# A change to a kernel

A Trainium2 kernel in raw Bass. Each change is traced through the code before it is run; then its result is given, and at the end why.

## The inputs

From the reference program:

~~~python
kernel_name = 'mk_rec_standalone_d1_rec_r8_85f9b7'
~~~

The reference program's inputs, by name, type and shape:

~~~text
r_sequence_ids: int32 [2048, 200]
r_retrieved_indices: int32 [2048, 50]
L0_rec_item_embeddings: float32 [12500, 512]
L0_rec_W_rec: float32 [512, 512]
L0_rec_b_rec: float32 [512]
L0_rec_gate_W: float32 [512, 1024]
L0_rec_gate_b: float32 [512]
L0_rec_proj_W: float32 [12500, 512]
L0_rec_proj_b: float32 [12500]
~~~

## The kernel

This version passes the check below. Parts that the changes do not touch are left out, as marked.

~~~python
import itertools
from collections import deque
from contextlib import ExitStack
import concourse.bass as bass
from concourse import mybir
F32 = mybir.dt.float32
F16 = mybir.dt.float16
I32 = mybir.dt.int32
U8 = mybir.dt.uint8
ALU = mybir.AluOpType
ACT = mybir.ActivationFunctionType
AX = mybir.AxisListType
P = 128
G = 512
KH = 4
H = 512
QUAD = 4
UNIT = 8
RING = 6
STAGE = 3
CVT = 3
SLOT = 2
GROUPS = 7
LANES = 2
LANE = 4
SUMMED = 4
NORM = 14
NORM_CHUNKS = 7
ROWS = 4
ROW_SLOTS = 3
BANKS = 5
COUNT_BANKS = 3
ABSENT = 512.0
F16_TOP = 14
EXP_BIAS = 127
USER, TURN, GATE = range(3)
FIRST_TURN = [(kind, m) for kind in (TURN, USER, GATE) for m in range(KH)]
FIRST_USER = [(kind, m) for kind in (USER, TURN, GATE) for m in range(KH)]
ORDER = {0: FIRST_TURN, 1: FIRST_USER, 2: FIRST_USER, 3: FIRST_USER}
PASS = {
    0: dict(pool=10, pieces=(6, 7, 8, 9, 12, 13, 14, 15, 21, 22, 23, 24), square=16, sum=17, high=19, low=19, diff=20,
            mix=26, fsum=28, flow=29),
    1: dict(pool=33, pieces=(35, 36, 36, 37, 38, 38, 39, 39, 46, 46, None, None), square=40, sum=41, high=42, low=42,
            diff=43),
}
LOGITS = {
    1: dict(pieces=(None,) * 10 + (0, 0), mix=0, fsum=4, flow=5),
    2: dict(pool=108, pieces=(110, 112, 114, 116, 124, 125, 126, 127, 139, 141, 143, 145), square=129, sum=131, high=132,
            low=134, diff=136, mix=147, fsum=152, flow=154),
    3: dict(pool=172, pieces=(174, 176, 178, 180, 256, 257, 258, 259, 269, 271, 273, 275), square=261, sum=263, high=264,
            low=266, diff=268, mix=277, fsum=283, flow=285),
}
WEIGHTS = dict(sum=1, high=(3, 3, 4), low=(3, 3, 4))
STRIPS = dict(square=(34, 36), sum=(36, 38), high=(38, 41), low=(41, 44))
ADDS_PASS = (0, 28, 56, 114)
ADDS_END = 246
class Plan:
    def __init__(self, seq_len, top_k, users, items, hidden):
        self.seq_len, self.top_k = seq_len, top_k
        self.users, self.items, self.hidden = users, items, hidden
        self.low_seq = seq_len - P
        self.chunks = -(-items // P)
        self.pairs = self.chunks // 2
        self.groups = users // G
        self.blocks = users // P
        self.quads = G // QUAD
        self.units = G // UNIT
        self.width = next(n for n in range(512, 0, -1) if items % n == 0)
        self.strips = items // self.width
        self.rounds = top_k // SLOT
        self.copies = 32
        assert self.chunks == 2 * self.pairs == NORM * NORM_CHUNKS and hidden == H
        assert self.groups == 4 and self.rounds * SLOT == top_k
        assert self.items + self.copies - 1 <= self.chunks * P
        self.place_batches()
    def quads_by(self, i, half=1):
        return max(0, min(self.quads, (2 * i + half - 5) * self.quads // 90))
    def units_by(self, i):
        return min(self.units, self.quads_by(i + 1) // 2 + 1)
    def place_batches(self):
# ... lines 81 to 84 left out
        lane = LANE // SLOT
        free = deque((group, None) for group in range(LANES * lane, GROUPS))
        free += [(group, ("lane", 1)) for group in range(lane, LANES * lane)]
        free.append((GROUPS, ("low",)))
        late = deque()
        uses = [0] * (GROUPS + 4)
# ... lines 91 to 113 left out
def pooling_program(nc, pl, ids, ret_ids, emb, w_rec_t, b_rec, w_gate_t, b_gate, proj_t, proj_b,
                    emb_parts, pool_dram, ret_dram, out):
    NQ, NP, NG, NB, K = pl.chunks, pl.pairs, pl.groups, pl.blocks, pl.top_k
    NS, W = pl.strips, pl.width
    GROUP_BLOCKS = G // P
    TURNS = 3 * NS
    STEPS = [(t, half * GROUP_BLOCKS + j) for half in range(2) for t in range(2) for j in range(GROUP_BLOCKS)]
    STEPS += [(t, j) for t in range(2, TURNS) for j in range(2 * GROUP_BLOCKS if t < NS else GROUP_BLOCKS)]
    LAST = len(STEPS)
    def ended(t):
        return 1 + max(n for n, (turn, j) in enumerate(STEPS) if turn <= t)
    strip_steps = {"square": {9: 2}, "sum": {10: 2}, "high": {12: 2}, "low": {12: 2}}
    for t in range(3, TURNS):
        begun = STEPS.index((t - 1, 0))
        if t < NS:
            strip_steps["square"][begun] = t
            strip_steps["sum"][begun + 2] = t
        strip_steps["high"][begun + (3 if t <= NS else 0)] = t
        strip_steps["low"][begun + (4 if t <= NS else 1)] = t
    def group_of_step(t, j):
        return j // GROUP_BLOCKS if t < NS else t // NS + 1
    with ExitStack() as scope:
        def sem(name):
            return scope.enter_context(nc.semaphore(name))
        def sb(name, shape, dt):
            return scope.enter_context(nc.sbuf_tensor(name, shape, dt))
# ... lines 140 to 146 left out
        recip = sb("recip", [P, G], F32)
# ... lines 148 to 155 left out
        small = sb("small", [P, 4], F32)
# ... lines 157 to 165 left out
        def part_of(tile, at, bytes_, dt):
            return tile[:, at:at + bytes_].bitcast(dt)
# ... lines 168 to 214 left out
        SW = KH * W
# ... lines 216 to 233 left out
        pooled_ps = scope.enter_context(nc.psum_tensor("pooled_ps", [P, KH, 512], F32))
        count_ps = scope.enter_context(nc.psum_tensor("count_ps", [P, COUNT_BANKS, 512], F32))
        spare_ps = scope.enter_context(nc.psum_tensor("spare_ps", [P, 512], F32))
# ... lines 237 to 251 left out
        present_counted = sem("present_counted")
        recip_made = sem("recip_made")
        early_in = [sem(f"early_in{s}") for s in range(STAGE)]
        stage_in = [sem(f"stage_in{s}") for s in range(STAGE)]
# ... lines 256 to 308 left out
        def wait_pair(eng, p):
            g, i = divmod(p, NP)
            if i == NP - 1:
                eng.wait_ge(pooled_done, KH * (g + 1))
            else:
                eng.wait_ge(pair_pooled, g * (NP - 1) + i + 1)
        def staged(i):
            if STAGE <= i < 2 * STAGE:
                return early_stage[:, i - STAGE]
            return stage[:, i % STAGE]
        def staged_in(i):
            if STAGE <= i < 2 * STAGE:
                return early_in[i - STAGE], 16
            return stage_in[i % STAGE], 16 * (1 if i < STAGE else i // STAGE)
        def ring_loads(p):
            return sum(1 for q in range(NP, p + 1) if q % RING == p % RING)
        def wait_ret_stored(eng, block):
            if block < SUMMED:
                eng.wait_ge(lane_stored[block], 16)
            else:
                eng.wait_ge(ret_stored[block % 2], 16 * ((block - SUMMED) // 2 + 1))
        def lane_landed(block, a):
            turns = 1 if block < LANES else block - LANES + 2
            return 16 * turns * len(range(a, K, LANE))
        def adds_by_pass(g, i):
            if g <= 0:
                return 0
            return ADDS_PASS[g - 1] + min(ADDS_PASS[g] - ADDS_PASS[g - 1], (i + 1) * (ADDS_PASS[g] - ADDS_PASS[g - 1]) // 47)
        def products(places, at):
            cost = {USER: 3 * KH, TURN: KH, GATE: 6 * KH}
            return sum(cost[ORDER[g][piece][0]] for g, place in places.items() for piece in range(12)
                       if "pieces" in place and place["pieces"][piece] == at)
        pass_work = list(itertools.accumulate(16 + products(PASS, i) for i in range(NP)))
        block_work = list(itertools.accumulate(3 * KH + products(LOGITS, n) for n in range(ADDS_END + 1)))
        def adds_in_last(i):
            first, last = ADDS_PASS[NG - 2:NG]
            return first + (last - first) * pass_work[i] // pass_work[-1]
        def adds_by_block(n):
            first, last = ADDS_PASS[NG - 1], len(pl.adds)
            return first if n < 0 else first + (last - first) * block_work[min(n, ADDS_END)] // block_work[-1]
        parts = emb_parts.rearrange("p (c t h) -> p c t h", t=2, h=H)
        table = emb.rearrange("p (c h) -> p c h", h=H)
        proj = proj_t.rearrange("(k p) i -> p k i", p=P)
        block0 = scope.enter_context(nc.Block())
        @block0.sync
        def _(sp):
            def load_ids(g):
                if g > 0:
                    sp.wait_ge(ids_ready, g)
                sp.dma_start(raw, ids[:, g]).then_inc(ids_in, 16)
            def load_stage(i):
                sp.dma_start(staged(i), table[:, 2 * i:2 * i + 2]).then_inc(staged_in(i)[0], 16)
            def store_parts(i):
                sp.wait_ge(low_made, i + 1)
                sp.dma_start(parts[:, 2 * i:2 * i + 2], ring_v[:, i % RING]).then_inc(ring_stored[i % RING], 16)
            def load_parts(p):
                i = p % NP
                wait_pair(sp, p - RING)
                if p - RING < NP:
                    sp.wait_ge(ring_stored[p % RING], 16 * ((p - RING) // RING + 1))
                sp.wait_ge(ring_stored[i % RING], 16 * (i // RING + 1))
                sp.dma_start(ring_v[:, p % RING], parts[:, 2 * i:2 * i + 2]).then_inc(ring_in[p % RING], 16)
            def store_pool(g):
                sp.wait_ge(pooled_moved, KH * (g + 1))
                sp.dma_start(pool_dram[g], pool_out).then_inc(pool_stored, 16)
            def load_pool(g):
                sp.wait_ge(pool_stored, 16 * (g + 1))
                if g > 0:
                    sp.wait_ge(fused_low, g)
                else:
                    sp.wait_ge(weight_low, 3)
                sp.dma_start(pool_t, pool_dram[g]).then_inc(pool_in, 16)
            def load_strip(t):
                c = t % NS
                if t >= 2:
                    sp.wait_ge(strip_low, t - 1)
                sp.dma_start(strip[:, t % 2], proj[:, :, c * W:(c + 1) * W]).then_inc(strip_in[t % 2], 16)
            def load_bias(t):
                c = t % NS
                if t >= 2:
                    sp.wait_ge(logits_moved, ended(t - 2))
                sp.dma_start(bias[:, t % 2], proj_b.rearrange("(a n) -> a n", a=1)[:, c * W:(c + 1) * W]
                             .broadcast_to((P, W))).then_inc(bias_in[t % 2], 16)
# ... lines 392 to 412 left out
            for g in range(1, NG):
                for i in range(NP):
                    load_parts(g * NP + i)
                    if i == 12:
                        store_pool(g - 1)
                    if i == 20 and g == 1:
                        load_ids(3)
                    if g == NG - 2:
                        if i == 38:
                            sp.wait_ge(cvt_made, g * NP + 32)
                            sp.dma_start(raw_gate, w_gate_t.rearrange("(k p) n -> p k n", p=P)).then_inc(gate_in, 16)
                        if i == 46:
                            sp.wait_ge(cvt_made, g * NP + 40)
                            sp.dma_start(raw_rec, w_rec_t.rearrange("(k p) n -> p k n", p=P)).then_inc(rec_in, 16)
                    if g == NG - 1:
                        if i == 10:
                            load_pool(0)
                        if i == 36:
                            load_pool(1)
                        if i == 34:
                            sp.wait_ge(cvt_made, (NG - 1) * NP + strip_pairs)
                            load_strip(0)
                            load_strip(1)
            sp.wait_ge(cvt_made, (NG - 1) * NP + bias_pairs)
            load_bias(0)
            store_pool(NG - 1)
            for t in range(TURNS):
                if t + 2 < TURNS:
                    load_strip(t + 2)
                if t == 4:
                    load_pool(2)
                if t == 20:
                    load_pool(3)
# ... lines 446 to 448 left out
        def _(pool):
            source = emb.rearrange("p (c h) -> (p c) h", h=H)
            def column(block, n):
                return bass.IndirectOffsetOnAxis(ret_rows[:, block * K + n:block * K + n + 1], 0)
            def gather_batch(block, r):
                group = pl.group_of[block, r]
                event = pl.freed_by[block, r]
                if event is not None:
                    kind = event[0]
                    if kind == "low":
                        pool.wait_ge(low_made, NP)
                    elif kind == "cvt":
# ... lines 461 to 465 left out
                for a in range(SLOT):
                    pool.indirect_dma_start(slots[group][:, a], None, source, column(block, r * SLOT + a))\
                        .then_inc(gather_in[group], 16)
            def store_ret(block):
                pool.wait_ge(ret_made, block - SUMMED + 1)
                pool.dma_start(ret_dram[:, block], slots[pl.group_of[block, 0]][:, 0]).then_inc(ret_stored[block % 2], 16)
            def store_lane(block):
                pool.wait_ge(lane_made, block + 1)
                pool.dma_start(ret_dram[:, block], gathered[:, block % LANES * LANE if block < LANES else 0])\
                    .then_inc(lane_stored[block], 16)
            def gather_lane(block, turn):
                lane = block if block < LANES else 0
                for n in range(turn * LANE, min(turn * LANE + LANE, K)):
                    a = n % LANE
                    to, landed = gathered[:, lane * LANE + a], sum_in[lane][a]
                    if turn == 0:
                        pool.indirect_dma_start(to, None, source, column(block, n)).then_inc(landed, 16)
                    else:
                        pool.wait_ge(landed, lane_landed(block, a) - 16 * len(range(a, K, LANE)) + 16 * turn)
                        pool.indirect_dma_start(to, None, source, column(block, n), compute_op=ALU.add).then_inc(landed, 16)
            pool.iota(columns_i, [[1, P]], base=0, channel_multiplier=0)
            pool.iota(last_row_i, [[0, 1]], base=0, channel_multiplier=1)
# ... lines 488 to 504 left out
            def load_ret(g):
                assert stored >= 4 * g + 4
                for block in range(4 * g, 4 * g + 4):
                    wait_ret_stored(pool, block)
                if g == 0:
                    pool.wait_ge(quad_counted, NG * pl.quads)
                else:
                    pool.wait_ge(gate_used, g)
                pool.dma_start(ret_raw, ret_dram[:, 4 * g:4 * g + 4]).then_inc(raw_in, 16)
            stored = SUMMED
            for index, (block, r) in enumerate(pl.batches):
# ... lines 516 to 537 left out
                event = pl.freed_by[block, r]
                if event is not None and event[0] == "add":
                    while stored < NB and event[1] > pl.last_add[stored]:
                        store_ret(stored)
# ... lines 542 to 548 left out
        def _(dve):
            def prepare_ids(g):
                dve.drain()
                dve.wait_ge(ids_in, 16 * (g + 1))
                dve.tensor_scalar(chunk_of, raw, -1.0, None, ALU.add)
                dve.tensor_scalar(chunk_key, raw, 0.0, ABSENT, ALU.is_equal, ALU.mult)
                if g > 0:
                    dve.wait_ge(present_counted, g)
                dve.tensor_scalar(present[:], raw, 0.0, None, ALU.not_equal)
                dve.drain()
                dve.tensor_scalar(clamped, chunk_of, 0.0, float(pl.items - 1), ALU.max, ALU.min)
                dve.drain()
                dve.tensor_scalar(raw, clamped, P - 1, None, ALU.bitwise_and)
                dve.tensor_scalar(clamped, clamped, 7, None, ALU.logical_shift_right)
                dve.drain()
                dve.tensor_tensor(row_key, raw, chunk_key, ALU.add)
# ... lines 565 to 567 left out
            def make_hots(n):
                u = n % pl.units
                if n >= 2:
                    dve.wait_ge(quad_counted, 2 * (n - 1))
                rk = row_key[:, u * 16:u * 16 + 16].rearrange("p (k a v) -> p k a v", a=1, v=2)
                ck = chunk_key[:, u * 16:u * 16 + 16].rearrange("p (k a v) -> p k a v", a=1, v=2)
                cols = pair_columns[:].rearrange("p (a c) v -> p a c v", a=1)
                dve.tensor_tensor(row_hots[:, n % 2], cols.broadcast_to((P, 8, P, 2)),
                                  rk.broadcast_to((P, 8, P, 2)), ALU.is_equal)
                dve.tensor_tensor(chunk_hots[:, n % 2], cols[:, :, 0:NQ].broadcast_to((P, 8, NQ, 2)),
                                  ck.broadcast_to((P, 8, NQ, 2)), ALU.is_equal).then_inc(hots_made, 1)
            def split_low(i):
                dve.wait_ge(high_made, i + 1)
                dve.scalar_tensor_tensor(ring_v[:, i % RING, :, 1, :], staged(i), small[:, 1:2],
                                         ring_v[:, i % RING, :, 0, :], ALU.mult, ALU.subtract).then_inc(low_made, 1)
            def make_recip(g):
                dve.wait_ge(present_counted, g + 1)
                dve.drain()
                dve.tensor_scalar(recip[:], spare_ps[:], 1.0, None, ALU.max)
                dve.drain()
                dve.reciprocal(recip[:], recip[:])
                dve.drain()
                dve.tensor_scalar(recip[:], recip[:], small[:, 2:3], None, ALU.mult)
                dve.drain().then_inc(recip_made, 1)
            def move_pooled(g):
                if g > 0:
                    dve.wait_ge(pool_stored, 16 * g)
                for m in range(KH):
                    dve.wait_ge(pooled_done, KH * g + m + 1)
                    dve.tensor_tensor(pool_out[:, m], pooled_ps[:, m], recip[:], ALU.mult).then_inc(pooled_moved, 1)
            def finish_lane(block):
                at = (block if block < LANES else 0) * LANE
                for a in range(LANE):
                    dve.wait_ge(sum_in[at // LANE][a], lane_landed(block, a))
                dve.tensor_tensor(gathered[:, at:at + 2], gathered[:, at:at + 2], gathered[:, at + 2:at + 4], ALU.add)
                dve.drain()
                dve.tensor_tensor(gathered[:, at], gathered[:, at], gathered[:, at + 1], ALU.add).then_inc(lane_made, 1)
            def add_batch(k):
                block, r = pl.adds[k]
                total, more = pl.group_of[block, 0], pl.group_of[block, r]
                if r == 1:
                    dve.wait_ge(gather_in[total], 16 * SLOT * pl.landed[block, 0])
                dve.wait_ge(gather_in[more], 16 * SLOT * pl.landed[block, r])
                dve.drain()
                dve.tensor_tensor(slots[total], slots[total], slots[more], ALU.add).then_inc(added, 1)
                if r == pl.rounds - 1:
                    dve.drain()
                    dve.tensor_tensor(slots[total][:, 0], slots[total][:, 0], slots[total][:, 1], ALU.add)\
                        .then_inc(ret_made, 1)
            def users_over_rows(g):
                dve.wait_ge(dense_moved, 12 * g + 8)
                dve.drain()
                dve.tensor_tensor(user_t, user_t, ret_t, ALU.subtract)
            def mix(g, part):
                dve.drain()
                if part == 0:
                    dve.wait_ge(dense_moved, 12 * (g + 1))
                    dve.tensor_tensor(user_t, user_t, gate_t, ALU.mult)
                    dve.drain().then_inc(gate_used, 1)
                else:
                    dve.tensor_tensor(user_t, user_t, ret_t, ALU.add).then_inc(fused_made, 1)
            def scale_fused(g):
                dve.wait_ge(fused_summed, g + 1)
                dve.drain()
                scale_from_squares(dve, spare_ps[:, 4 + g:5 + g], expo[:], fused_scale[:, g:g + 1],
                                   fused_unscale[:, g:g + 1])
                dve.drain().then_inc(fused_scaled, 1)
            def fused_part(g, part):
                return fused[g // 2][:, part, :, (g % 2) * G:(g % 2 + 1) * G]
            def low_fused(g):
                dve.wait_ge(fused_high, g + 1)
                dve.scalar_tensor_tensor(fused_part(g, 1), user_t, fused_scale[:, g:g + 1], fused_part(g, 0),
                                         ALU.mult, ALU.subtract).then_inc(fused_low, 1)
            def scale_strip(c):
                dve.wait_ge(strip_summed, c + 1)
                dve.drain()
                scale_from_squares(dve, spare_ps[:, c % 2:c % 2 + 1], expo[:], strip_scale[:, c:c + 1],
                                   strip_unscale[:, c:c + 1])
                dve.drain().then_inc(strip_scaled, 1)
            def low_strip(t):
                c = t % NS
                dve.wait_ge(strip_high, t + 1)
                dve.scalar_tensor_tensor(strip_parts[:, t % 2, 1], strip[:, t % 2], strip_scale[:, c:c + 1],
                                         strip_parts[:, t % 2, 0], ALU.mult, ALU.subtract).then_inc(strip_low, 1)
            def scale_out(t, groups=None):
                c = t % NS
                first, last = groups or ((0, 2) if t < NS else (t // NS + 1, t // NS + 2))
                at = first if t < NS else 0
                dve.drain()
                dve.tensor_scalar(out_scale[:, t % 2, at:at + last - first], fused_unscale[:, first:last],
                                  strip_unscale[:, c:c + 1], None, ALU.mult)
            def scale_weights():
                dve.wait_ge(weight_summed, 1)
                for w in range(2):
                    dve.drain()
                    scale_from_squares(dve, spare_ps[:, 8 + w:9 + w], expo[:], weight_scale[:, w:w + 1],
                                       weight_unscale[:, w:w + 1])
                dve.drain()
                dve.tensor_scalar(user_unscale, weight_unscale[:, 0:1], small[:, 2:3], None, ALU.mult)
                dve.drain().then_inc(weight_scaled, 1)
            def low_weight(w):
                scale = weight_scale[:, 0:1] if w == 0 else weight_scale[:, 1:2]
                dve.wait_ge(weight_high, w + 1)
                dve.scalar_tensor_tensor(weight_parts[w][:, 1], weight_raws[w], scale, weight_parts[w][:, 0],
                                         ALU.mult, ALU.subtract).then_inc(weight_low, 1)
            def low_pool(g):
                dve.wait_ge(pool_high, g + 1)
                dve.scalar_tensor_tensor(pool_parts[:, 1], pool_t, small[:, 1:2], pool_parts[:, 0],
                                         ALU.mult, ALU.subtract).then_inc(pool_low, 1)
            def scale_both(g):
                dve.wait_ge(both_summed, g + 1)
                dve.drain()
                scale_from_squares(dve, spare_ps[:, 10 + g:11 + g], expo[:], both_scale[:, g:g + 1],
                                   gate_unscale[:, g:g + 1])
                dve.drain()
                dve.tensor_scalar(gate_unscale[:, g:g + 1], gate_unscale[:, g:g + 1], weight_unscale[:, 1:2], None, ALU.mult)
                dve.drain().then_inc(both_scaled, 1)
            def low_both(g, part):
                if part == 0:
                    dve.wait_ge(both_high, 2 * g + 1)
                    dve.scalar_tensor_tensor(user_parts[:, 1], user_t, both_scale[:, g:g + 1], user_parts[:, 0],
                                             ALU.mult, ALU.subtract).then_inc(both_low, 1)
                else:
                    dve.wait_ge(both_high, 2 * g + 2)
                    for half in range(2):
                        at = slice(half * KH // 2, (half + 1) * KH // 2)
                        dve.scalar_tensor_tensor(ret_low[half], ret_t[:, at], both_scale[:, g:g + 1], ret_high[:, at],
                                                 ALU.mult, ALU.subtract).then_inc(both_low, 1)
            def dense_step(at, places):
                if places is PASS:
                    if WEIGHTS["sum"] == at:
                        scale_weights()
                    for w in range(3):
                        if WEIGHTS["low"][w] == at:
                            low_weight(w)
                for g, place in places.items():
                    if place.get("pool") == at:
                        low_pool(g)
                    if place.get("sum") == at:
                        scale_both(g)
                    apart = 1 if g > 1 else 0
                    for part in range(2):
                        if "low" in place and place["low"] + apart * part == at:
                            low_both(g, part)
                    if place.get("diff") == at:
                        users_over_rows(g)
                    for part in range(2):
                        if "mix" in place and place["mix"] + apart * part == at:
                            mix(g, part)
                    if place.get("fsum") == at:
                        scale_fused(g)
                    if place.get("flow") == at:
                        low_fused(g)
            dve.wait_ge(columns_made, 1)
            dve.tensor_copy(pair_columns[:], columns_i.rearrange("p (c a) -> p c a", a=1).broadcast_to((P, P, 2)))
            dve.tensor_scalar(last_row_i, last_row_i, pl.copies - 1, None, ALU.bitwise_and)
            dve.drain()
            dve.tensor_scalar(last_row, last_row_i, float(pl.items - 1), None, ALU.add)
            prepare_ids(0)
            make_hots(0)
            make_hots(1)
            def make_ret_rows(first, last):
                at = slice(first * K, last * K)
                dve.tensor_scalar(wrapped[:, at], ret_rows[:, at], 0.0, float(pl.items), ALU.is_lt, ALU.mult)
                dve.drain()
                dve.tensor_tensor(wrapped[:, at], wrapped[:, at], ret_rows[:, at], ALU.add)
                dve.drain()
                dve.tensor_scalar(ret_rows[:, at], wrapped[:, at], 0.0, last_row, ALU.max, ALU.min)
                dve.drain()
                dve.tensor_scalar(chunk_i[:, at], ret_rows[:, at], 7, None, ALU.logical_shift_right)
                dve.drain()
                dve.tensor_scalar(ret_rows[:, at], ret_rows[:, at], P - 1, None, ALU.bitwise_and)
                dve.drain()
                dve.scalar_tensor_tensor(ret_rows[:, at], ret_rows[:, at], float(NQ), chunk_i[:, at], ALU.mult, ALU.add)
                dve.drain().then_inc(ret_rows_made, 1)
            dve.wait_ge(ret_ids_in, 16)
            make_ret_rows(0, LANES)
            for n in range(2, pl.units):
                make_hots(n)
                if n == 57:
                    dve.wait_ge(norm_summed, 1)
                    dve.tensor_reduce(small[:, 0:1], pooled_ps[:, 0, 0:NORM], AX.X, ALU.add)
                    dve.drain()
                    scale_from_squares(dve, small[:, 0:1], expo[:], small[:, 1:2], small[:, 2:3])
                    dve.drain().then_inc(scale_made, 1)
            split_low(0)
            split_low(1)
            split_low(2)
            prepare_ids(1)
            split_low(3)
            make_hots(pl.units)
            make_hots(pl.units + 1)
            for g in range(NG):
                if g == NG - 1:
                    move_pooled(g - 1)
                    make_recip(g)
                made = 2
                for i in range(NP):
                    if g < NG - 1 and i == 8:
                        make_recip(g)
                    if g == 0 and i == 10:
                        make_ret_rows(LANES, NB)
                    if g == 0 and i in (42, 44):
                        finish_lane((i - 42) // 2)
                    if g in (1, 2) and i == 44:
                        finish_lane(g + 1)
                    if g + 1 < NG:
                        while made < pl.units_by(i):
                            make_hots((g + 1) * pl.units + made)
                            made += 1
                    if g == 0 and 0 < i < NP - 3:
                        split_low(i + 3)
                    if g == NG - 1 and i > 0:
                        wait_pair(dve, g * NP + i - 1)
                    if g == NG - 1:
                        dense_step(i, PASS)
                        for c in range(2):
                            if STRIPS["sum"][c] == i:
                                scale_strip(c)
                            if STRIPS["low"][c] == i:
                                low_strip(c)
                        for k in range(adds_in_last(i - 1) if i > 0 else ADDS_PASS[NG - 2], adds_in_last(i)):
                            add_batch(k)
                    else:
                        for k in range(adds_by_pass(g, i - 1) if i > 0 else adds_by_pass(g - 1, NP - 1), adds_by_pass(g, i)):
                            add_batch(k)
                if g + 2 < NG:
                    move_pooled(g)
                    prepare_ids(g + 2)
                    make_hots((g + 2) * pl.units)
                    make_hots((g + 2) * pl.units + 1)
            move_pooled(NG - 1)
            dve.drain()
            scale_out(0, (0, 1))
            scale_out(1, (0, 1))
            dve.drain()
            for n, (t, j) in enumerate(STEPS):
                r, v = divmod(n, ROWS)
                if v == 0 and r >= ROW_SLOTS:
                    dve.wait_ge(rows_stored[r % ROW_SLOTS], 16 * (r // ROW_SLOTS))
                if j == 0:
                    dve.wait_ge(bias_in[t % 2], 16 * (t // 2 + 1))
                dve.wait_ge(logits_made, n + 1)
                dve.scalar_tensor_tensor(rows[:, r % ROW_SLOTS, v], logit_ps[n % BANKS][:, 0:W],
                                         out_scale[:, t % 2, j // GROUP_BLOCKS:j // GROUP_BLOCKS + 1], bias[:, t % 2],
                                         ALU.mult, ALU.add).then_inc(logits_moved, 1)
                if n in strip_steps["sum"]:
                    scale_strip(strip_steps["sum"][n])
                if n in strip_steps["low"]:
                    made = strip_steps["low"][n]
                    low_strip(made)
                    if made % NS > 0:
                        scale_out(made)
                        dve.drain()
                dense_step(n, LOGITS)
                if n == LOGITS[1]["flow"]:
                    scale_out(0, (1, 2))
                    scale_out(1, (1, 2))
                    dve.drain()
                for k in range(adds_by_block(n - 1), adds_by_block(n)):
                    add_batch(k)
                if t + 1 in (NS, 2 * NS) and n + 1 == ended(t):
                    dve.drain()
                    scale_out(t + 1)
                    dve.drain()
        @block0.scalar
        def _(act):
            def move_quad(q):
                g, k = divmod(q, pl.quads)
                act.wait_ge(quad_counted, q + 1)
                act.activation(counts_v[:, g % 2, :, k * QUAD:(k + 1) * QUAD],
                               count_ps[:, q % COUNT_BANKS, 0:QUAD * NQ].rearrange("p (u c) -> p c u", u=QUAD),
                               ACT.Copy).then_inc(quad_moved, 1)
            def square_norm(n):
                act.wait_ge(norm_in[n % 3], 16 * (n // 3 + 1))
                act.activation(norm_stage[:, n % 3], norm_stage[:, n % 3], ACT.Square, accum_out=norm[:, n:n + 1])\
                    .then_inc(norm_squared, 1)
            def split_high(i):
                act.wait_ge(*staged_in(i))
                if i >= RING:
                    wait_pair(act, i - RING)
                    act.wait_ge(ring_stored[i % RING], 16 * (i // RING))
                act.activation(ring_v[:, i % RING, :, 0, :], staged(i), ACT.Copy, scale=small[:, 1:2])\
                    .then_inc(high_made, 1)
            def widen(p):
                g, i = divmod(p, NP)
                if i == 0:
                    act.wait_ge(quad_moved, (g + 1) * pl.quads)
                if p >= CVT:
                    wait_pair(act, p - CVT)
                act.activation(cvt[:, p % CVT], counts_v[:, g % 2, 2 * i:2 * i + 2], ACT.Copy).then_inc(cvt_made, 1)
            def square_weight(w):
                act.wait_ge((rec_in, gate_in, gate_in)[w], 16)
                act.wait_ge(cvt_made, (NG - 2) * NP + 8)
                if w != 1:
                    act.wait_ge(weight_squared, 1 if w == 2 else 2)
                act.activation(weight_junk, weight_raws[w], ACT.Square, accum_out=weight_sq[:, w:w + 1])\
                    .then_inc(weight_squared, 1)
            def high_weight(w):
                act.wait_ge(weight_scaled, 1)
                if w == 2:
                    act.wait_ge(weight_low, 2)
                scale = weight_scale[:, 0:1] if w == 0 else weight_scale[:, 1:2]
                act.activation(weight_parts[w][:, 0], weight_raws[w], ACT.Copy, scale=scale).then_inc(weight_high, 1)
            def high_pool(g):
                act.wait_ge(pool_in, 16 * (g + 1))
                if g == 0:
                    act.wait_ge(weight_low, 3)
                act.activation(pool_parts[:, 0], pool_t, ACT.Copy, scale=small[:, 1:2]).then_inc(pool_high, 1)
            def move_dense(g, s):
                z = 12 * g + s
# ... lines 879 to 897 left out
            def square_both(g):
                act.wait_ge(dense_moved, 12 * g + 8)
                act.activation(user_junk, user_t, ACT.Square, accum_out=both_sq[:, 2 * g:2 * g + 1])
                act.activation(ret_junk, ret_t, ACT.Square, accum_out=both_sq[:, 2 * g + 1:2 * g + 2])\
                    .then_inc(both_squared, 1)
            def high_both(g):
                act.wait_ge(both_scaled, g + 1)
                act.activation(user_parts[:, 0], user_t, ACT.Copy, scale=both_scale[:, g:g + 1]).then_inc(both_high, 1)
                act.activation(ret_high, ret_t, ACT.Copy, scale=both_scale[:, g:g + 1]).then_inc(both_high, 1)
            def square_fused(g):
                act.wait_ge(fused_made, g + 1)
                act.activation(ret_t, user_t, ACT.Square, accum_out=fused_sq[:, g:g + 1]).then_inc(fused_squared, 1)
            def high_fused(g):
# ... lines 911 to 917 left out
                act.activation(fused[g // 2][:, 0, :, (g % 2) * G:(g % 2 + 1) * G], user_t, ACT.Copy,
                               scale=fused_scale[:, g:g + 1]).then_inc(fused_high, 1)
            def dense_step(at, places):
                if places is PASS:
                    for w in range(3):
                        if WEIGHTS["high"][w] == at:
                            high_weight(w)
                for g, place in places.items():
                    if place.get("pool") == at:
                        high_pool(g)
                    for piece in range(12):
                        if "pieces" in place and place["pieces"][piece] == at:
                            move_dense(g, piece)
                    if place.get("square") == at:
                        square_both(g)
                    if place.get("high") == at:
                        high_both(g)
                    if "mix" in place and place["mix"] + (1 if g > 1 else 0) == at:
                        square_fused(g)
                    if place.get("fsum") == at:
                        high_fused(g)
            def square_strip(c):
                act.wait_ge(strip_in[c % 2], 16 * (c // 2 + 1))
                if c > 2:
                    act.wait_ge(logits_made, ended(c - 2))
                junk = strip2_junk if c == 2 else square_junk[:, c % 2]
                act.activation(junk, strip[:, c % 2], ACT.Square, accum_out=strip_sq[:, c:c + 1])\
                    .then_inc(strip_squared, 1)
            def high_strip(t):
                c = t % NS
                act.wait_ge(strip_in[t % 2], 16 * (t // 2 + 1))
                act.wait_ge(strip_scaled, c + 1)
                if t >= 2:
                    act.wait_ge(logits_made, ended(t - 2))
                act.activation(strip_parts[:, t % 2, 0], strip[:, t % 2], ACT.Copy, scale=strip_scale[:, c:c + 1])\
                    .then_inc(strip_high, 1)
            def store_rows(r):
                t, j = STEPS[r * ROWS]
                c = t % NS
                first = group_of_step(t, j) * GROUP_BLOCKS
                act.wait_ge(logits_moved, ROWS * (r + 1))
                act.dma_start(out.rearrange("(b p) i -> p b i", p=P)[:, first:first + ROWS, c * W:(c + 1) * W],
                             rows[:, r % ROW_SLOTS]).then_inc(rows_stored[r % ROW_SLOTS], 16)
            def store_last_rows(v):
                act.wait_ge(logits_moved, LAST - ROWS + v + 1)
                act.dma_start(out.rearrange("(b p) i -> p b i", p=P)[:, pl.blocks - ROWS + v, (NS - 1) * W:],
                             rows[:, (LAST // ROWS - 1) % ROW_SLOTS, v]).then_inc(last_stored, 16)
# ... lines 965 to 1019 left out
        def _(pe):
            def count_present(g):
                pe.wait_ge(ids_ready, g + 1)
                if g > 0:
                    pe.wait_ge(recip_made, g)
                asked = present[:].rearrange("p (k t v) -> p k t v", t=2, v=2)
                for part in range(2):
                    last = pe.matmul(spare_ps[:].rearrange("p (k v) -> p k v", v=2), ones_h[:], asked[:, :, part, :],
                                     start=(part == 0), stop=(part == 1))
                last.then_inc(present_counted, 1)
            def count_quad(q):
# ... lines 1031 to 1041 left out
                last.then_inc(quad_counted, 1)
            def pool_half(g, i, half):
                p = g * NP + i
                if half == 0:
# ... lines 1046 to 1060 left out
                if i < NP - 1 and half == 1:
                    last.then_inc(pair_pooled, 1)
            def split_products(to, weights, high, low, m, first, last):
                for k in range(KH):
                    for at, (w, x) in enumerate(((0, high[k]), (0, low[k]), (1, high[k]))):
                        done = pe.matmul(to, weights[:, w, k, m * P:(m + 1) * P], x,
                                         start=(first and k == 0 and at == 0), stop=(last and k == KH - 1 and at == 2))
                return done
            def dense_piece(g, s):
# ... lines 1070 to 1083 left out
                else:
                    pe.wait_ge(both_low, 3 * g + 3)
                    high, low = ([user_parts[:, t, k] for k in range(KH)] for t in range(2))
                    split_products(to, w_gate[:, :, 0:KH], high, low, m, True, False)
                    high, low = [ret_high[:, k] for k in range(KH)], [ret_low[k // 2][:, k % 2] for k in range(KH)]
                    last = split_products(to, w_gate[:, :, KH:2 * KH], high, low, m, False, True)
                last.then_inc(dense_made, 1)
            sums_made = {"weight": 0, "both": 0, "fused": 0, "strip": 0}
            def wait_sums_read(kind):
                pe.wait_ge(recip_made, NG)
                if sums_made["weight"] > 0:
                    pe.wait_ge(weight_scaled, sums_made["weight"])
# ... lines 1096 to 1102 left out
            def sum_weights():
                wait_sums_read("weight")
                pe.wait_ge(weight_squared, 3)
                pe.matmul(spare_ps[:, 8:9], ones_f[:], weight_sq[:, 0:1], start=True, stop=True)
                pe.matmul(spare_ps[:, 9:10], ones_f[:], weight_sq[:, 1:2], start=True, stop=False)
                pe.matmul(spare_ps[:, 9:10], ones_f[:], weight_sq[:, 2:3], start=False, stop=True)\
                    .then_inc(weight_summed, 1)
            def sum_both(g):
                wait_sums_read("both")
                pe.wait_ge(both_squared, g + 1)
                pe.matmul(spare_ps[:, 10 + g:11 + g], ones_f[:], both_sq[:, 2 * g:2 * g + 1], start=True, stop=False)
                pe.matmul(spare_ps[:, 10 + g:11 + g], ones_f[:], both_sq[:, 2 * g + 1:2 * g + 2], start=False, stop=True)\
                    .then_inc(both_summed, 1)
            def sum_fused(g):
                wait_sums_read("fused")
                pe.wait_ge(fused_squared, g + 1)
                pe.matmul(spare_ps[:, 4 + g:5 + g], ones_f[:], fused_sq[:, g:g + 1], start=True, stop=True)\
                    .then_inc(fused_summed, 1)
            def dense_step(at, places):
                if places is PASS and WEIGHTS["sum"] == at:
                    sum_weights()
                for g, place in places.items():
                    for piece in range(12):
                        if "pieces" in place and place["pieces"][piece] == at:
                            dense_piece(g, piece)
                    if place.get("sum") == at:
                        sum_both(g)
                    if place.get("fsum") == at:
                        sum_fused(g)
            def sum_strip(c):
                wait_sums_read("strip")
                pe.wait_ge(strip_squared, c + 1)
                pe.matmul(spare_ps[:, c % 2:c % 2 + 1], ones_f[:], strip_sq[:, c:c + 1], start=True, stop=True)\
                    .then_inc(strip_summed, 1)
            def make_logits(n):
# ... lines 1138 to 1152 left out
                                         start=(k == 0 and at == 0), stop=(k == KH - 1 and at == 2))
                last.then_inc(logits_made, 1)
            pe.wait_ge(consts_made, 1)
            count_present(0)
            for q in range(pl.quads):
                count_quad(q)
                if q == 108:
                    pe.wait_ge(norm_squared, NORM)
                    pe.matmul(pooled_ps[:, 0, 0:NORM], ones_f[:], norm[:], start=True, stop=True)\
                        .then_inc(norm_summed, 1)
            for g in range(NG):
                counted = 0
                for i in range(NP):
                    if g == 0 and i == 0:
                        pe.wait_ge(scale_made, 1)
                    if g + 1 < NG and i == 10:
                        count_present(g + 1)
                    for half in range(2):
                        while g + 1 < NG and counted < pl.quads_by(i, half):
                            count_quad((g + 1) * pl.quads + counted)
                            counted += 1
                        pool_half(g, i, half)
                    if g == NG - 1:
                        dense_step(i, PASS)
                        for c in range(2):
                            if STRIPS["sum"][c] == i:
                                sum_strip(c)
            for n, (t, j) in enumerate(STEPS):
                make_logits(n)
                if n in strip_steps["sum"]:
                    sum_strip(strip_steps["sum"][n])
                dense_step(n, LOGITS)
def scale_from_squares(dve, squares, expo, scale, unscale):
    dve.tensor_scalar(expo, squares.bitcast(I32), 23, None, ALU.logical_shift_right)
    dve.drain()
    dve.tensor_scalar(expo, expo, float(EXP_BIAS + 2), None, ALU.add)
    dve.drain()
    dve.tensor_scalar(expo, expo, 1, None, ALU.logical_shift_right)
    dve.drain()
    dve.tensor_scalar(expo, expo, -1.0, float(2 * EXP_BIAS + F16_TOP + 1), ALU.mult, ALU.add)
    dve.drain()
    dve.tensor_scalar(expo, expo, float(2 * EXP_BIAS - 1), None, ALU.min)
    dve.drain()
    dve.tensor_scalar(scale.bitcast(I32), expo, 23, None, ALU.logical_shift_left)
    dve.drain()
    dve.tensor_scalar(expo, expo, -1.0, float(2 * EXP_BIAS), ALU.mult, ALU.add)
    dve.drain()
    dve.tensor_scalar(unscale.bitcast(I32), expo, 23, None, ALU.logical_shift_left)
def kernel(r_sequence_ids, r_retrieved_indices, L0_rec_item_embeddings, L0_rec_W_rec, L0_rec_b_rec,
           L0_rec_gate_W, L0_rec_gate_b, L0_rec_proj_W, L0_rec_proj_b):
# ... lines 1203 to 1206 left out
    table = np.asarray(L0_rec_item_embeddings)
    items, hidden = table.shape
    users, seq_len = seq.shape
    pl = Plan(seq_len, ret.shape[1], users, items, hidden)
    ids = np.zeros((P, 2, users), seq.dtype)
    ids[:, 0] = seq.T[:P]
# ... lines 1213 to 1215 left out
    emb = np.empty((pl.chunks * P, hidden), table.dtype)
    emb[:items] = table
    emb[items:] = table[-1]
    emb = np.ascontiguousarray(emb.reshape(pl.chunks, P, hidden).transpose(1, 0, 2)).reshape(P, -1)
    arrays = {
# ... lines 1221 to 1226 left out
    args = [nc.dram_tensor(name, a.shape, mybir.dt.from_np(a.dtype), kind="ExternalInput").ap()
            for name, a in arrays.items()]
    emb_parts = nc.dram_tensor("emb_parts", (P, pl.chunks * 2 * hidden), F16, kind="Internal").ap()
    pool_dram = nc.dram_tensor("pool_dram", (pl.groups, P, KH, G), F32, kind="Internal").ap()
    ret_dram = nc.dram_tensor("ret_dram", (P, pl.blocks, hidden), F32, kind="Internal").ap()
    out = nc.dram_tensor("logits", (users, items), F32, kind="ExternalOutput").ap()
# ... lines 1233 to 1236 left out
~~~

## The check

Each version is built for the chip and then run in the instruction-level simulator with its race detector on. The run must end, and the outputs must be finite and agree with the reference within bounds. A version can fail by a data race, a semaphore race, a deadlock, NaN or inf, wrong values, a read of memory that it has not written, or a refusal by the build. The simulator fills memory that was never written with NaN and refuses most reads of bytes that still belong to an earlier tile.

## Change 1, to the kernel above

~~~diff
--- before.py
+++ after.py
@@ -40,11 +40,11 @@
 PASS = {
     0: dict(pool=10, pieces=(6, 7, 8, 9, 12, 13, 14, 15, 21, 22, 23, 24), square=16, sum=17, high=19, low=19, diff=20,
             mix=26, fsum=28, flow=29),
-    1: dict(pool=33, pieces=(35, 36, 36, 37, 38, 38, 39, 39, 46, 46, None, None), square=40, sum=41, high=42, low=42,
-            diff=43),
+    1: dict(pool=34, pieces=(36, 36, 37, 37, 39, 39, 40, 40, 46, 46, None, None), square=41, sum=42, high=43, low=43,
+            diff=44),
 }
 LOGITS = {
-    1: dict(pieces=(None,) * 10 + (0, 0), mix=0, fsum=4, flow=5),
+    1: dict(pieces=(None,) * 10 + (0, 0), mix=0, fsum=3, flow=4),
     2: dict(pool=108, pieces=(110, 112, 114, 116, 124, 125, 126, 127, 139, 141, 143, 145), square=129, sum=131, high=132,
             low=134, diff=136, mix=147, fsum=152, flow=154),
     3: dict(pool=172, pieces=(174, 176, 178, 180, 256, 257, 258, 259, 269, 271, 273, 275), square=261, sum=263, high=264,
@@ -339,7 +339,8 @@
             return sum(cost[ORDER[g][piece][0]] for g, place in places.items() for piece in range(12)
                        if "pieces" in place and place["pieces"][piece] == at)
         pass_work = list(itertools.accumulate(16 + products(PASS, i) for i in range(NP)))
-        block_work = list(itertools.accumulate(3 * KH + products(LOGITS, n) for n in range(ADDS_END + 1)))
+        block_work = list(itertools.accumulate(3 * KH + products(LOGITS, n) if n > LOGITS[1]["flow"] else 0
+                                               for n in range(ADDS_END + 1)))
         def adds_in_last(i):
             first, last = ADDS_PASS[NG - 2:NG]
             return first + (last - first) * pass_work[i] // pass_work[-1]
@@ -427,7 +428,7 @@
                     if g == NG - 1:
                         if i == 10:
                             load_pool(0)
-                        if i == 36:
+                        if i == 35:
                             load_pool(1)
                         if i == 34:
                             sp.wait_ge(cvt_made, (NG - 1) * NP + strip_pairs)
@@ -580,15 +581,17 @@
                 dve.wait_ge(high_made, i + 1)
                 dve.scalar_tensor_tensor(ring_v[:, i % RING, :, 1, :], staged(i), small[:, 1:2],
                                          ring_v[:, i % RING, :, 0, :], ALU.mult, ALU.subtract).then_inc(low_made, 1)
-            def make_recip(g):
+            def make_recip(g, half):
+                at = slice(half * G // 2, (half + 1) * G // 2)
                 dve.wait_ge(present_counted, g + 1)
                 dve.drain()
-                dve.tensor_scalar(recip[:], spare_ps[:], 1.0, None, ALU.max)
-                dve.drain()
-                dve.reciprocal(recip[:], recip[:])
-                dve.drain()
-                dve.tensor_scalar(recip[:], recip[:], small[:, 2:3], None, ALU.mult)
-                dve.drain().then_inc(recip_made, 1)
+                dve.tensor_scalar(recip[:, at], spare_ps[:, at], 1.0, None, ALU.max)
+                dve.drain()
+                dve.reciprocal(recip[:, at], recip[:, at])
+                dve.drain()
+                dve.tensor_scalar(recip[:, at], recip[:, at], small[:, 2:3], None, ALU.mult)
+                if half == 1:
+                    dve.drain().then_inc(recip_made, 1)
             def move_pooled(g):
                 if g > 0:
                     dve.wait_ge(pool_stored, 16 * g)
@@ -693,18 +696,14 @@
                         at = slice(half * KH // 2, (half + 1) * KH // 2)
                         dve.scalar_tensor_tensor(ret_low[half], ret_t[:, at], both_scale[:, g:g + 1], ret_high[:, at],
                                                  ALU.mult, ALU.subtract).then_inc(both_low, 1)
-            def dense_step(at, places):
+            def dense_parts(at, places):
                 if places is PASS:
-                    if WEIGHTS["sum"] == at:
-                        scale_weights()
                     for w in range(3):
                         if WEIGHTS["low"][w] == at:
                             low_weight(w)
                 for g, place in places.items():
                     if place.get("pool") == at:
                         low_pool(g)
-                    if place.get("sum") == at:
-                        scale_both(g)
                     apart = 1 if g > 1 else 0
                     for part in range(2):
                         if "low" in place and place["low"] + apart * part == at:
@@ -714,10 +713,16 @@
                     for part in range(2):
                         if "mix" in place and place["mix"] + apart * part == at:
                             mix(g, part)
+                    if place.get("flow") == at:
+                        low_fused(g)
+            def dense_scales(at, places):
+                if places is PASS and WEIGHTS["sum"] == at:
+                    scale_weights()
+                for g, place in places.items():
+                    if place.get("sum") == at:
+                        scale_both(g)
                     if place.get("fsum") == at:
                         scale_fused(g)
-                    if place.get("flow") == at:
-                        low_fused(g)
             dve.wait_ge(columns_made, 1)
             dve.tensor_copy(pair_columns[:], columns_i.rearrange("p (c a) -> p c a", a=1).broadcast_to((P, P, 2)))
             dve.tensor_scalar(last_row_i, last_row_i, pl.copies - 1, None, ALU.bitwise_and)
@@ -760,12 +765,13 @@
             for g in range(NG):
                 if g == NG - 1:
                     move_pooled(g - 1)
-                    make_recip(g)
+                    make_recip(g, 0)
+                    make_recip(g, 1)
                 made = 2
                 for i in range(NP):
-                    if g < NG - 1 and i == 8:
-                        make_recip(g)
-                    if g == 0 and i == 10:
+                    if g < NG - 1 and i in (8, 10):
+                        make_recip(g, (i - 8) // 2)
+                    if g == 0 and i == 12:
                         make_ret_rows(LANES, NB)
                     if g == 0 and i in (42, 44):
                         finish_lane((i - 42) // 2)
@@ -780,14 +786,16 @@
                     if g == NG - 1 and i > 0:
                         wait_pair(dve, g * NP + i - 1)
                     if g == NG - 1:
-                        dense_step(i, PASS)
+                        dense_parts(i, PASS)
                         for c in range(2):
-                            if STRIPS["sum"][c] == i:
-                                scale_strip(c)
                             if STRIPS["low"][c] == i:
                                 low_strip(c)
                         for k in range(adds_in_last(i - 1) if i > 0 else ADDS_PASS[NG - 2], adds_in_last(i)):
                             add_batch(k)
+                        dense_scales(i, PASS)
+                        for c in range(2):
+                            if STRIPS["sum"][c] == i:
+                                scale_strip(c)
                     else:
                         for k in range(adds_by_pass(g, i - 1) if i > 0 else adds_by_pass(g - 1, NP - 1), adds_by_pass(g, i)):
                             add_batch(k)
@@ -819,7 +827,8 @@
                     if made % NS > 0:
                         scale_out(made)
                         dve.drain()
-                dense_step(n, LOGITS)
+                dense_scales(n, LOGITS)
+                dense_parts(n, LOGITS)
                 if n == LOGITS[1]["flow"]:
                     scale_out(0, (1, 2))
                     scale_out(1, (1, 2))
~~~

### Trace

1. The hunks, in the diff's order.
- `PASS[1]` moves pool to 34, the pieces to 36..40 and 46, square/sum/high/low/diff to 41/42/43/43/44. `LOGITS[1]` moves fsum to 3 and flow to 4. Touched: `pool_t`, `pool_parts`, `user_t`, `ret_t`, `spare_ps` columns.
- `block_work` gives weight 0 to n up to `LOGITS[1]["flow"]`, which changes how many `add_batch` calls fall in each block step.
- Sync: `load_pool(1)` at i=35 instead of 36; semaphore `pool_in`.
- `make_recip(g, half)` works on 256 columns of `recip` and `spare_ps`; `recip_made` rises only at half 1.
- The DVE `dense_step` splits into `dense_parts` and `dense_scales`.
- DVE loop: for g<3 the halves go at i=8 and i=10; `make_ret_rows(LANES, NB)` moves to i=12.
- In the last pass the scales follow the adds; in the logits loop the scales precede the parts.

2. `load_pool(1)`: it waits `pool_stored` 32 and `fused_low` 1. `fused_low` 1 comes from DVE i=29. `store_pool(1)` was issued at g=2, i=12. At i=35 sync first issues `load_parts(3*NP+35)`, which waits on pair p-6, that is i=29. Nothing there needs the pool load. `low_pool(1)` at i=34 waits `pool_high`, and ACT waits `pool_in`. At DVE i=34 the cycle question is whether sync can reach its i=35. `load_parts` for i=35 needs pair 29 pooled, and i=34 needs `cvt_made`. `strip_pairs` is in a part left out, so its value is not guessed; the order of loads 34 and 35 around it is not decidable further. Loads through pair 35 depend on pairs through 29, which are earlier than 34.

3. `PASS[1]` chain: square 41, sum 42, high/low 43, diff 44. `scale_both(1)` now comes at the end of DVE i=42, and `low_both` at 43 follows it in DVE order with a drain inside `scale_both`. For group 0, sum 17 precedes low 19, and fsum 28 precedes flow 29. Weights: sum at 1, low at 3. In each case the scale is still earlier than the part that uses it. `dense_piece` and `move_dense` are partly left out.

4. `make_recip` operands: `spare_ps[:, at]` is 256 fp32 columns of one bank, read as a single PSUM input into SBUF, which is legal for VectorE. Half 0 writes `recip[:, 0:256]`, half 1 `recip[:, 256:512]`; each starts with a drain, and drains separate the dependent ops. Half 0's last write is unsignalled, but the half 1 chain's final drain covers it. Values stay complete.

5. Who waits on `recip_made`? PE `count_present(g)` with g>0 has `pe.wait_ge(recip_made, g)`. It is called as `count_present(g + 1)` at PE i=10, before the `for half` loop of i=10. So at g=0, i=10 PE waits `recip_made` ≥ 1, and that increment now comes at the start of DVE iteration i=10. The question is whether DVE can finish iterations 0..9 without anything PE does after that wait.

6. DVE iterations contain `while made < pl.units_by(i): make_hots((g + 1) * pl.units + made)`, and `make_hots(n)` waits `quad_counted` ≥ 2*(n-1). Constants: quads = 512/4 = 128, units = 512/8 = 64. `quads_by(i, half) = (2i+half-5)*128//90`, and `units_by(i) = quads_by(i+1)//2 + 1`.
- i=0: quads_by(1) is negative, clamped to 0, so units_by = 1; `made` starts at 2 and nothing is made.
- i=7: quads_by(8) = 12*128//90 = 17, units_by = 9, last unit index 8, n=72, wait 142.
- i=8: quads_by(9) = 14*128//90 = 19, units_by = 10, index 9, n=73, wait 144.
- i=9: quads_by(10) = 16*128//90 = 22, units_by = 12, indices 10 and 11, n=74 and 75, waits 146 and 148.

7. PE side. Before the pass loop it counts 128 quads of group 0. In the loop it counts until `counted` reaches `quads_by(i, half)`. Through i=9, half=1, the bound is (18+1-5)*128//90 = 1792//90 = 19. So `quad_counted` can be at most 128+19 = 147 when PE reaches i=10. The body of `count_quad` is partly left out, but its closing `last.then_inc(quad_counted, 1)` is printed. ACT's `act.wait_ge(quad_counted, q + 1)` and the pool's `NG * pl.quads` agree with one increment per quad.

8. The two sides meet. DVE at g=0, i=9 reaches `make_hots(75)` and waits for 148. PE has supplied 147 and stands at `recip_made` ≥ 1. The next `count_quad` (quad 147, zero-based) is in PE's i=10 half loop, after that wait. DVE's `make_recip(0, 1)` is in iteration 10, after the blocked `make_hots`. Each engine's stream is in program order, so neither can pass.

9. Does the arithmetic agree with the kernel before the change? There `make_recip(g)` sat at the head of i=8, so DVE only had to pass i=7, whose highest wait was 142, below 147. The wait then closed with margin 5. Moving the increment to i=10 brings the wait to 148, margin -1. The half 0 call at i=8 does not help, since `if half == 1:` guards the increment. Could another increment of `recip_made` save it? `recip_made` is printed as incremented only in `make_recip`, and the left-out parts of the DVE program do not include the pass loop.

10. Remaining places. `make_ret_rows(LANES, NB)` at i=12 delays `ret_rows_made`; the deadlock comes earlier. Logits order: fsum at 3 then flow at 4, and `scale_out(0, (1, 2))` at n=4 follows `low_fused(1)`. The first blocks of group 1 are at step 8, since STEPS runs t=0 and t=1 over j 0..3 first, so `out_scale` is written in time. `block_work[4]` = 0 and the final sum is positive, so there is no division by zero. Before g=0, i=9, half 0's read of `spare_ps` is ordered by `present_counted` and PE's later `recip_made` wait, and its accesses to `recip` by the drains; no race is found ahead of the stall.

11. Weighing: the one certain fault is the circular wait in pass 0: DVE in `make_hots(75)` for `quad_counted` 148, PE in `count_present(1)` for `recip_made` 1. It holds on every schedule and stops the run long before the logits. The other retimed places show no fault in the printed lines. The forecast is a deadlock.

Verdict before the run: it deadlocks (chance of passing: 3 in 100).

### Result

The version deadlocked.

~~~text
DeadlockException: Deadlock detected!
simulate(): machine quiescent with 15 timeline(s) still parked — deadlock:
  Core 0: PE waits for DVE, DVE waits for PE.
  Core 0: PE is stuck at I-12158 (Matmult, kernel.py:1036): recip_made (Sem116) is 0 and must be >= 1. DVE I-4302 (Drain, just before kernel.py:576) would add 1, but comes 9 instructions after I-4291, where DVE is stuck; 3 more instructions would add to it.
  Core 0: DVE is stuck at I-4291 (TensorTensor, kernel.py:576): quad_counted (Sem113) is 147 and must be >= 148. PE I-12169 (Matmul
~~~

## Trying a fix

Step 8 found this: PE is stuck in `count_present(1)` on `recip_made` 0 of 1, DVE in `make_hots(75)` on `quad_counted` 147 of 148; the message is cut there. The second half, hence the increment, must return to i=8, with the first half at i=6.

~~~diff
--- before.py
+++ after.py
@@ -770,6 +770,6 @@
                 made = 2
                 for i in range(NP):
-                    if g < NG - 1 and i in (8, 10):
-                        make_recip(g, (i - 8) // 2)
+                    if g < NG - 1 and i in (6, 8):
+                        make_recip(g, (i - 6) // 2)
                     if g == 0 and i == 12:
                         make_ret_rows(LANES, NB)
~~~

Before DVE's i=8 the highest `quad_counted` wait is 142, below 147, and each later pass adds 128 to both. At i=6 `present_counted` is already due and `recip` was last read before the pass, so the earlier half is safe. The remaining risk is a second fault hidden in the retimed last pass, whose aliased buffers and gather waits are partly in left-out lines; passing is likely. Chance of passing: 83 in 100.

The patched version passed the check.

The run confirms that the circular wait is gone and that the retimed places run in the simulator; the patched version was not run on a chip. No run tested the other hunks alone.

The patch cures the fault. It gives up only the later trips, 8 and 10, for the two halves, which stay two trips apart. "must return to i=8" is too strong: before i=9 the highest `quad_counted` wait in pass 0 is 144, so by these waits i=9 would also do (not run).

## Why change 1 failed

The rule comes from the code: of two in-order streams, neither may hold the increment that the other needs behind a wait that the other can meet only after it has that increment. Before the change, the increment at the head of i=8 stood in pass 0 behind `quad_counted` waits of at most 142, which PE's 147 met; at i=10 it stood behind the wait for 148.

The Trainium skill's page "Debugging Trainium Hangs" names unsatisfiable semaphore waits as a hang cause, so a chip would hang too (not run).

The trace in hindsight. The forecast was right, and its cause is the one reported. Steps 6 to 8 decided it, and the message prints both values. Step 9's earlier requirement of 142, margin 5, recounts correctly.

Step 2 rested partly on the left-out `strip_pairs`, and step 3 left `dense_piece` and `move_dense` open. The deadlock in pass 0 says nothing about them. The patched version keeps those retimed places, so its pass settles them for the simulator only. Step 10's points about `make_ret_rows`, `block_work` and `scale_out` close the same way.

To carry over. When a semaphore increment is moved later, or a wait for it earlier, in interleaved loops, count what the waiter has supplied before its wait and what the incrementing engine must wait for before reaching the increment. Do this trip by trip, including which call comes first within the trip.
